# A change to a kernel

A Trainium2 kernel in Tile for eight cores. Each change is traced through the code before it is run; then its result is given, and at the end why.

## The inputs

From the reference program:

~~~python
kernel_name = 'mk_adj_resnorm_d2_adj_64_36567a'
def setup_float32(seed: int = 0):
    np.random.seed(seed)
    _w = jnp.asarray
    def _rec_inputs():
        import jax
        import jax.numpy as jnp
        _gk = jax.random.key(0)
        x = -0.0002928 + 1 * jax.random.normal(jax.random.fold_in(_gk, 1), (8, 2048, 64), jnp.float32)
        _w = (1.0 + jnp.arange(2048, dtype=jnp.float32)) ** -0.5
        _w = _w / _w.mean()
        _pij = jnp.clip(0.00390625 * _w[:, None] * _w[None, :], 0.0, 1.0)
        _a = jax.random.uniform(jax.random.fold_in(_gk, 2), (2048, 2048)) < _pij
        _a = jnp.logical_or(_a, jnp.swapaxes(_a, -1, -2))
        _a = jnp.logical_or(_a, jnp.eye(2048, dtype=bool))
        _af = _a.astype(jnp.float32)
        _af = _af / jnp.maximum(_af.sum(-1, keepdims=True), 1.0)
        adj = _af
        return x, adj
    x, adj = _rec_inputs()
    def _L0_gnn_setup():
        import jax, jax.numpy as jnp
        import numpy as np
        key = jax.random.key(0)
        ks = jax.random.split(key, 5)
        B, N, IN, OUT, K, D = (32, 2048, 64, 64, 3, 16)
        x = jax.random.normal(ks[0], (B, N, IN), dtype=jnp.float32)
        A = jax.random.uniform(ks[1], (N, N), dtype=jnp.float32)
        A = A / jnp.sum(A, axis=-1, keepdims=True)
        embedding = jax.random.normal(ks[2], (N, D), dtype=jnp.float32) * 0.3
        weight = jax.random.normal(ks[3], (D, K, IN, OUT), dtype=jnp.float32) * 0.1
        bias = jax.random.normal(ks[4], (D, OUT), dtype=jnp.float32) * 0.1
        return {'x': x, 'A': A, 'embedding': embedding, 'weight': weight, 'bias': bias}
    _L0_gnn_all = _L0_gnn_setup()
    _L0_gnn_in = {k: v for k, v in _L0_gnn_all.items() if k in ('embedding', 'weight', 'bias', )}
    del _L0_gnn_all
    def _L1_gnn_setup():
        import jax, jax.numpy as jnp
        import numpy as np
        CHEB_K = 3
        EMBED_DIM = 16
        DIM_IN = 64
        DIM_OUT = 64
        key = jax.random.key(0)
        k1, k2, k3, k4, k5 = jax.random.split(key, 5)
        B, N, C, D = (32, 2048, DIM_IN, EMBED_DIM)
        x = jax.random.normal(k1, (B, N, C), dtype=jnp.float32)
        node_embeddings = jax.random.normal(k2, (N, D), dtype=jnp.float32)
        lap = jax.random.normal(k3, (N, N), dtype=jnp.float32) / jnp.sqrt(jnp.float32(N))
        weights_pool = jax.random.normal(k4, (D, CHEB_K + 1, C, DIM_OUT), dtype=jnp.float32) * 0.05
        bias_pool = jax.random.normal(k5, (D, DIM_OUT), dtype=jnp.float32) * 0.05
        return {'x': x, 'node_embeddings': node_embeddings, 'lap': lap, 'weights_pool': weights_pool, 'bias_pool': bias_pool}
    _L1_gnn_all = _L1_gnn_setup()
    _L1_gnn_in = {k: v for k, v in _L1_gnn_all.items() if k in ('node_embeddings', 'weights_pool', 'bias_pool', )}
    del _L1_gnn_all
    return {
        "x": x,
        "adj": adj,
        "L0_gnn_embedding": _L0_gnn_in["embedding"],
        "L0_gnn_weight": _L0_gnn_in["weight"],
        "L0_gnn_bias": _L0_gnn_in["bias"],
        "L1_gnn_node_embeddings": _L1_gnn_in["node_embeddings"],
        "L1_gnn_weights_pool": _L1_gnn_in["weights_pool"],
        "L1_gnn_bias_pool": _L1_gnn_in["bias_pool"],
    }
def setup_inputs():
    return {k: jnp.asarray(v).astype(jnp.bfloat16) for k, v in setup_float32(0).items()}
~~~

## The kernel

This version passes the check below. Lines that stand in the diff are not repeated here, as marked.

~~~python
from concourse import mybir
import concourse.bass as bass
from concourse.masks import make_identity
BF = mybir.dt.bfloat16
F32 = mybir.dt.float32
ALU = mybir.AluOpType
AF = mybir.ActivationFunctionType
AX = mybir.AxisListType
GROUPS = [list(range(8))]
def input_shard_spec():
    return {}
class Kern:
    def __init__(self, tc, ins, outs, sb, ps):
        self.tc, self.nc, self.ins, self.out, self.sb, self.ps = tc, tc.nc, ins, outs[0], sb, ps
        self.flip = 0
    def evac(self, out, in_, scale=None, eng=None):
        nc = self.nc
        if eng is None:
            self.flip = (self.flip + 1) % 9
            eng = "s" if self.flip % 2 == 0 or self.flip == 1 else "v"
        if eng == "s":
            if scale is None:
                nc.scalar.copy(out, in_)
            else:
                nc.scalar.activation(out=out, in_=in_, func=AF.Copy, scale=scale)
        else:
            if scale is None:
                nc.vector.tensor_copy(out, in_)
            else:
                nc.vector.tensor_scalar(out=out, in0=in_, scalar1=scale, scalar2=None, op0=ALU.mult)
    def mm_bank(self):
        return self.ps.tile([128, 512], F32, name="mmb", tag="mm", bufs=4)
    def mm_bank_bf(self):
        return self.ps.tile([128, 1024], BF, name="mmt", tag="mm", bufs=4)
    def big_bank(self):
        return self.ps.tile([128, 512], F32, name="bigb", tag="big", bufs=4)
    def load(self):
        nc, sb, ins = self.nc, self.sb, self.ins
        pid = nc.sync.partition_id()
        own = bass.ds(pid * 2, 2)
        t = lambda shape, name, dt=BF: sb.tile(shape, dt, name=name)
        self.e_all = t([128, 16, 16], "e_all")
        self.e_own = [t([128, 2, 16], "e_own0"), t([128, 2, 16], "e_own1")]
        self.bias = [t([16, 64], "bias0"), t([16, 64], "bias1")]
# ... lines 45 to 91 stand in the diff
        nc.gpsimd.memset(self.XB[0][64:128, :, 0], 0.0)
        self.WA = [sb.tile([128, 128, 2, 64], BF, name="WA0", tag="WA"), None]
        self.WB = [t([128, 64, 2, 64], "WB0"), t([128, 128, 2, 64], "WB1")]
        self.AT = t([128, 16, 2, 128], "AT")
# ... lines 96 to 132 stand in the diff
                nc.tensor.transpose(
                    p[:, 128 * i : 128 * i + 128],
# ... lines 135 to 218 stand in the diff
        r = 64 + 32 * g
        ev = self.eT[0][r : r + 16].rearrange("p q (a j) -> p j q a", j=2)
        for k in range(4):
# ... lines 222 to 255 stand in the diff
            self.resid = [self.sb.tile([128, 128, 8], BF, name=f"resid{i}") for i in range(2)]
        for h in range(2):
            p = self.mm_bank_bf()
            for b in range(4):
                nc.tensor.transpose(p[:, 128 * b : 128 * b + 128], src(4 * h + b), self.ident[:])
            pv = p[:, 0:512].rearrange("p (b j) -> p b j", b=4)
            for q in range(2):
                self.evac(
                    self.XA[l][0:64, :, q, 4 * h : 4 * h + 4].rearrange("c j b -> c b j"),
                    pv[64 * q : 64 * q + 64], eng="s",
                )
            nc.vector.tensor_tensor(
                out=self.resid[l][:, :, 4 * h : 4 * h + 4].rearrange("p j b -> p b j"),
                in0=pv,
                in1=self.bT[l][:].unsqueeze(1).to_broadcast([128, 4, 128]),
                op=ALU.add,
            )
    def evac_T(self, dst, r0, h, pv, scale=None):
        for b2 in range(2):
            self.evac(
                dst[r0 : r0 + 64].rearrange("c j q (h k b) -> c h b k q j", h=2, k=2)[:, h, b2],
                pv[64 * b2 : 64 * b2 + 64], scale=scale, eng="sv"[b2],
            )
    def evac_T0(self, h, pv, scale):
        for jp in range(2):
            for b2 in range(2):
                self.evac(
                    self.XB[0][64 * jp : 64 * jp + 64, :, jp].rearrange("c a q (h k b) -> c h b k q a", h=2, k=2)[:, h, b2],
                    pv[64 * b2 : 64 * b2 + 64].rearrange("p k q (a j) -> p j k q a", j=2)[:, jp],
                    scale=scale, eng="sv"[b2],
                )
# ... lines 287 to 303 stand in the diff
            for k in range(2):
# ... lines 305 to 323 stand in the diff
            pv = p[:].rearrange("p (k q j) -> p k q j", k=2, q=2)
            for k in range(2):
                for t in range(16):
                    c0 = 256 * (t % 2) + 128 * k
                    nc.tensor.matmul(
# ... lines 329 to 338 stand in the diff
            nc.tensor.matmul(
                b[:], lhsT=self.ident[:],
                rhs=self.resid[l][:, 32 * k : 32 * k + 32].unsqueeze(2).to_broadcast([128, 32, 2, 8]),
                start=True, stop=False,
            )
            for j in range(32):
                J = 32 * k + j
                nc.tensor.matmul(
                    b[:, 16 * j : 16 * j + 16],
                    lhsT=self.WA[l][:, J].rearrange("p q o -> p (q o)"),
                    rhs=self.XA[l][:, J].rearrange("p q b -> p (q b)"),
# ... lines 350 to 356 stand in the diff
            n = 16 if l == 0 else 32
            w = 512 // n
            for j in range(n):
                J = n * k + j
                nc.tensor.matmul(
                    b[:, w * j : w * j + w],
                    lhsT=self.WB[l][:, J].rearrange("p q o -> p (q o)"),
                    rhs=self.XB[l][:, J].rearrange("p j q b -> p (j q b)" if l == 0 else "p q b -> p (q b)"),
                    start=False, stop=j == n - 1,
                )
            bv = b[:].rearrange("p (j q b) -> p q b j", q=2, b=8)
# ... lines 368 to 451 stand in the diff
~~~

## The check

Each version is built for the chip and then run in the instruction-level simulator with its race detector on. The run must end, and the outputs must be finite and agree with the reference within bounds. A version can fail by a data race, a semaphore race, a deadlock, NaN or inf, wrong values, a read of memory that it has not written, or a refusal by the build. The simulator fills memory that was never written with NaN and refuses most reads of bytes that still belong to an earlier tile. Tile gives a tile its slot at its first write; tiles of one tag take their slots in the order in which the code first writes them, while other ready work may be reordered; a deadlock over slots is found when the kernel is built.

## Change 1, to the kernel above

~~~diff
--- before.py
+++ after.py
@@ -45,47 +45,53 @@
         self.a_sb = sb.tile([128, 2, 2048], BF, name="a_sb", tag="apt")
         self.x_all = sb.tile([128, 8192], BF, name="x_all", tag="xall")
         self.xo = sb.tile([128, 8, 2, 64], BF, name="xo", tag="xo")
-        self.wraw = [sb.tile([128, 128, 64], BF, name="wraw0", tag="wr"), t([128, 128, 64], "wraw1")]
+        self.wr = t([128, 128, 64], "wr")
+        self.wrB = sb.tile([128, 128, 64], BF, name="wrB", tag="wrB")
         e0, e1 = ins["L0_gnn_embedding"], ins["L1_gnn_node_embeddings"]
-        for l in range(2):
-            nc.vector.memset(self.wraw[l][0:64, 64:128, :], 0.0)
-        nc.scalar.dma_start(out=self.e_all[:], in_=e1.rearrange("(j t) d -> j t d", t=16))
-        nc.sync.dma_start(out=self.e_own[0][:], in_=e0.rearrange("(j t) d -> j t d", t=16)[:, own, :])
-        nc.sync.dma_start(out=self.e_own[1][:], in_=e1.rearrange("(j t) d -> j t d", t=16)[:, own, :])
-        nc.sync.dma_start(out=self.a_sb[:], in_=ins["adj"].rearrange("(j t) m -> j t m", t=16)[:, own, :])
-        W0 = ins["L0_gnn_weight"]
-        W1 = ins["L1_gnn_weights_pool"]
-        for l, W in ((0, W0), (1, W1)):
-            f = W.rearrange("d k i o -> d (k i) o")
-            kb = 64 if l == 0 else 128
-            for g in range(2):
-                nc.scalar.dma_start(out=self.wraw[l][32 * g : 32 * g + 16], in_=f[:, 0:128, :])
-                nc.scalar.dma_start(out=self.wraw[l][32 * g + 16 : 32 * g + 32, 0:64], in_=f[:, 128:192, :])
-                nc.scalar.dma_start(out=self.wraw[l][64 + 32 * g : 80 + 32 * g, 0:kb], in_=f[:, 128 : 128 + kb, :])
-            if l == 0:
-                xv = self.x_all[:].rearrange("p (b f) -> p b f", b=8)
-                for h in range(2):
-                    nc.sync.dma_start(
-                        out=xv[:, 4 * h : 4 * h + 4],
-                        in_=ins["x"][4 * h : 4 * h + 4].rearrange("b (j t) c -> j b (t c)", t=16),
-                    )
-                nc.sync.dma_start(
-                    out=self.xo[:], in_=ins["x"].rearrange("b (j t) c -> j b t c", t=16)[:, :, own, :]
-                )
-                nc.scalar.dma_start(out=self.bias[0][:], in_=ins["L0_gnn_bias"][:, :])
-                nc.scalar.dma_start(out=self.bias[1][:], in_=ins["L1_gnn_bias_pool"][:, :])
-    def consts(self):
-        nc, sb = self.nc, self.sb
         self.ident = sb.tile([128, 128], BF, name="ident")
         make_identity(nc, self.ident[:])
-        self.cmat = sb.tile([128, 128], BF, name="cmat")
+        nc.gpsimd.memset(self.wr[:, 64:128, :], 0.0)
+        W0 = ins["L0_gnn_weight"].rearrange("d k i o -> d (k i) o")
+        W1 = ins["L1_gnn_weights_pool"].rearrange("d k i o -> d (k i) o")
+        xv = self.x_all[:].rearrange("p (b f) -> p b f", b=8)
+        nc.scalar.dma_start(out=self.e_all[:], in_=e1.rearrange("(j t) d -> j t d", t=16))
+        for l, n in ((0, "L0_gnn_bias"), (1, "L1_gnn_bias_pool")):
+            nc.scalar.dma_start(out=self.bias[l][:], in_=ins[n][:, :])
+        nc.sync.dma_start(out=self.e_own[1][:], in_=e1.rearrange("(j t) d -> j t d", t=16)[:, own, :])
+        nc.sync.dma_start(out=self.e_own[0][:], in_=e0.rearrange("(j t) d -> j t d", t=16)[:, own, :])
+        nc.sync.dma_start(out=self.a_sb[:], in_=ins["adj"].rearrange("(j t) m -> j t m", t=16)[:, own, :])
+        def x_half(h):
+            nc.sync.dma_start(
+                out=xv[:, 4 * h : 4 * h + 4],
+                in_=ins["x"][4 * h : 4 * h + 4].rearrange("b (j t) c -> j b (t c)", t=16),
+            )
+        x_half(0)
+        for g in range(2):
+            nc.sync.dma_start(out=self.wr[32 * g : 32 * g + 16], in_=W0[:, 0:128, :])
+            nc.sync.dma_start(out=self.wr[32 * g + 16 : 32 * g + 32, 0:64], in_=W0[:, 128:192, :])
+        x_half(1)
+        for g in range(2):
+            nc.sync.dma_start(out=self.wr[64 + 32 * g : 80 + 32 * g, 0:64], in_=W0[:, 128:192, :])
+        nc.sync.dma_start(
+            out=self.xo[:], in_=ins["x"].rearrange("b (j t) c -> j b t c", t=16)[:, :, own, :]
+        )
+        for g in range(4):
+            nc.sync.dma_start(out=self.wrB[32 * g : 32 * g + 16], in_=W1[:, 128:256, :])
+        self.W1 = W1
+    def load_W1A(self):
+        for g in range(4):
+            self.nc.sync.dma_start(out=self.wr[32 * g : 32 * g + 16], in_=self.W1[:, 0:128, :])
+            self.nc.sync.dma_start(out=self.wr[32 * g + 16 : 32 * g + 32, 0:64], in_=self.W1[:, 128:192, :])
+    def consts(self):
+        nc, sb = self.nc, self.sb
+        t = lambda shape, name, dt=BF: sb.tile(shape, dt, name=name)
+        self.cmat = t([128, 128], "cmat")
         nc.gpsimd.memset(self.cmat[:], 0.0)
         for q in range(2):
             nc.gpsimd.memset(self.cmat[64 * q : 64 * q + 64, 64 * q : 64 * q + 64], -1.0 / 64)
         nc.gpsimd.tensor_tensor(out=self.cmat[:], in0=self.cmat[:], in1=self.ident[:], op=ALU.add)
-        self.eps = sb.tile([128, 1], F32, name="eps")
+        self.eps = t([128, 1], "eps", F32)
         nc.vector.memset(self.eps[:], 1e-5)
-        t = lambda shape, name, dt=BF: sb.tile(shape, dt, name=name)
         self.XA = [sb.tile([128, 128, 2, 8], BF, name="XA0", tag="XA"), None]
         self.XB = [sb.tile([128, 64, 2, 2, 8], BF, name="XB0", tag="XB"), None]
         nc.gpsimd.memset(self.XB[0][0:64, :, 1], 0.0)
@@ -96,37 +102,32 @@
         self.eT = [t([128, 2, 128], "eT0"), t([128, 2, 128], "eT1")]
         self.eT_all = t([128, 2048], "eT_all")
         self.bT = [t([128, 128], "bT0"), t([128, 128], "bT1")]
-    def embed(self):
-        nc, sb = self.nc, self.sb
-        for l in range(2):
-            rep = sb.tile([128, 2, 4, 32], BF, name=f"erep{l}")
-            src = self.e_own[l][:].unsqueeze(2).to_broadcast([128, 2, 4, 16])
-            nc.vector.tensor_copy(rep[:, :, :, 0:16], src)
-            nc.vector.tensor_scalar(
-                out=rep[:, :, :, 16:32], in0=src, scalar1=-1.0, scalar2=None, op0=ALU.mult
-            )
-            p = self.mm_bank_bf()
-            for q in range(2):
-                nc.tensor.transpose(
-                    p[:, 128 * q : 128 * q + 128], rep[:, q].rearrange("p g d -> p (g d)"), self.ident[:]
-                )
-            self.evac(self.eT[l][:].rearrange("p q j -> p (q j)"), p[:, 0:256], eng="v")
-            p = self.mm_bank()
-            for q in range(2):
-                nc.tensor.matmul(
-                    p[64 * q : 64 * q + 64, 0:128],
-                    lhsT=self.bias[l][:],
-                    rhs=self.eT[l][0:16, q, :],
-                    start=True,
-                    stop=True,
-                    tile_position=(0, 64 * q),
-                )
-            self.evac(self.bT[l][:], p[:, 0:128], eng="v")
-        rep = sb.tile([128, 16, 4, 32], BF, name="erepall", tag="t1all")
-        nc.gpsimd.memset(rep[:], 0.0)
-        nc.vector.tensor_copy(
-            rep[:, :, :, 0:16], self.e_all[:].unsqueeze(2).to_broadcast([128, 16, 4, 16])
-        )
+    def embed_own(self, l):
+        nc, sb = self.nc, self.sb
+        rep = sb.tile([128, 2, 4, 32], BF, name=f"erep{l}")
+        src = self.e_own[l][:].unsqueeze(2).to_broadcast([128, 2, 4, 16])
+        nc.vector.tensor_copy(rep[:, :, :, 0:16], src)
+        nc.vector.tensor_scalar(out=rep[:, :, :, 16:32], in0=src, scalar1=-1.0, scalar2=None, op0=ALU.mult)
+        p = self.mm_bank_bf()
+        for q in range(2):
+            nc.tensor.transpose(
+                p[:, 128 * q : 128 * q + 128], rep[:, q].rearrange("p g d -> p (g d)"), self.ident[:]
+            )
+        self.evac(self.eT[l][:].rearrange("p q j -> p (q j)"), p[:, 0:256], eng="s")
+    def bias_T(self, l):
+        nc = self.nc
+        p = self.mm_bank()
+        for q in range(2):
+            nc.tensor.matmul(
+                p[64 * q : 64 * q + 64, 0:128],
+                lhsT=self.bias[l][:], rhs=self.eT[l][0:16, q, :],
+                start=True, stop=True, tile_position=(0, 64 * q),
+            )
+        self.evac(self.bT[l][:], p[:, 0:128], eng="v")
+    def embed_all(self):
+        nc, sb = self.nc, self.sb
+        rep = sb.tile([128, 16, 8, 16], BF, name="erepall", tag="t1all")
+        nc.vector.tensor_copy(rep[:], self.e_all[:].unsqueeze(2).to_broadcast([128, 16, 8, 16]))
         for half in range(2):
             p = self.mm_bank_bf()
             for i in range(8):
@@ -135,84 +136,72 @@
                     rep[:, 8 * half + i].rearrange("p g d -> p (g d)"),
                     self.ident[:],
                 )
-            self.evac(self.eT_all[:, 1024 * half : 1024 * half + 1024], p[:])
-    def transposed_slices(self, src, dst):
-        nc = self.nc
-        for t4 in range(4):
-            p = self.mm_bank_bf()
-            pv = p[:].rearrange("p (t q j) -> p t q j", t=4, q=2)
-            for tt in range(4):
-                for q in range(2):
-                    nc.tensor.transpose(pv[:, tt, q], src(q, 4 * t4 + tt), self.ident[:])
-            self.evac(dst[:, 4 * t4 : 4 * t4 + 4].rearrange("p t q j -> p (t q j)"), p[:])
-    def softmax_q(self, q):
-        nc, sb = self.nc, self.sb
-        if q == 0:
-            self.P = sb.tile([128, 2, 2048], BF, name="P", tag="P")
+            self.evac(self.eT_all[:, 1024 * half : 1024 * half + 1024], p[:], eng="vs"[half])
+    def transposed_slices(self, src, dst, t4, eng):
+        nc = self.nc
+        p = self.mm_bank_bf()
+        pv = p[:].rearrange("p (t q j) -> p t q j", t=4, q=2)
+        for tt in range(4):
+            for q in range(2):
+                nc.tensor.transpose(pv[:, tt, q], src(q, 4 * t4 + tt), self.ident[:])
+        self.evac(dst[:, 4 * t4 : 4 * t4 + 4].rearrange("p t q j -> p (t q j)"), p[:], eng=eng)
+    def softmax(self):
+        nc, sb = self.nc, self.sb
+        self.P = sb.tile([128, 2, 2048], BF, name="P", tag="P")
+        mx = sb.tile([128, 2, 5], F32, name="mx")
+        st = sb.tile([128, 2, 4], F32, name="smst")
+        nc.vector.memset(mx[:, :, 4:5], 0.0)
         banks = []
-        mx = sb.tile([128, 5], F32, name=f"mx{q}")
-        st = sb.tile([128, 4], F32, name=f"smst{q}")
-        nc.vector.memset(mx[:, 4:5], 0.0)
-        for g in range(4):
-            b = self.big_bank()
-            nc.tensor.matmul(
-                b[:],
-                lhsT=self.eT[1][32 * g : 32 * g + 16, q, :],
-                rhs=self.eT_all[32 * g : 32 * g + 16, 512 * g : 512 * g + 512],
-                start=True,
-                stop=True,
-                tile_position=(32 * g, 0),
-            )
-            banks.append(b)
-        for g in range(4):
-            nc.vector.reduce_max(out=mx[:, g : g + 1], in_=banks[g][:], axis=AX.X)
-        nc.vector.reduce_max(out=st[:, 0:1], in_=mx[:], axis=AX.X, negate=False)
-        nc.vector.tensor_scalar(out=st[:, 0:1], in0=st[:, 0:1], scalar1=-1.0, scalar2=None, op0=ALU.mult)
-        for g in range(4):
-            nc.scalar.activation(
-                out=self.P[:, q, 512 * g : 512 * g + 512], in_=banks[g][:], func=AF.Exp, bias=st[:, 0:1]
-            )
-        nc.scalar.activation(out=st[:, 1:2], in_=st[:, 0:1], func=AF.Exp)
-        nc.vector.tensor_scalar(
-            out=self.P[:, q], in0=self.P[:, q], scalar1=st[:, 1:2], scalar2=None,
-            op0=ALU.max, op1=ALU.add, accum_out=st[:, 2:3],
-        )
-        nc.vector.reciprocal(st[:, 3:4], st[:, 2:3])
-        nc.gpsimd.tensor_scalar(
-            out=self.P[:, q], in0=self.P[:, q], scalar1=st[:, 3:4], scalar2=None, op0=ALU.mult
-        )
-    def wgen_A(self, l, g, i):
+        for q in range(2):
+            for g in range(4):
+                b = self.big_bank() if q == 0 else self.mm_bank()
+                nc.tensor.matmul(
+                    b[:],
+                    lhsT=self.eT[1][32 * g : 32 * g + 16, q, :],
+                    rhs=self.eT_all[32 * g : 32 * g + 16, 512 * g : 512 * g + 512],
+                    start=True, stop=True, tile_position=(32 * g, 0),
+                )
+                banks.append(b)
+        for q in range(2):
+            for g in range(4):
+                nc.vector.reduce_max(out=mx[:, q, g : g + 1], in_=banks[4 * q + g][:], axis=AX.X)
+            nc.vector.reduce_max(out=st[:, q, 0:1], in_=mx[:, q], axis=AX.X)
+            nc.vector.tensor_scalar(
+                out=st[:, q, 0:1], in0=st[:, q, 0:1], scalar1=-1.0, scalar2=None, op0=ALU.mult
+            )
+            nc.scalar.activation(out=st[:, q, 1:2], in_=st[:, q, 0:1], func=AF.Exp)
+            for g in range(4):
+                nc.scalar.activation(
+                    out=self.P[:, q, 512 * g : 512 * g + 512], in_=banks[4 * q + g][:],
+                    func=AF.Exp, bias=st[:, q, 0:1],
+                )
+        self.st = st
+    def softmax_norm(self):
+        nc, st = self.nc, self.st
+        for q in range(2):
+            nc.vector.tensor_scalar(
+                out=self.P[:, q], in0=self.P[:, q], scalar1=st[:, q, 1:2], scalar2=None,
+                op0=ALU.max, op1=ALU.add, accum_out=st[:, q, 2:3],
+            )
+            nc.vector.reciprocal(st[:, q, 3:4], st[:, q, 2:3])
+            nc.gpsimd.tensor_scalar(
+                out=self.P[:, q], in0=self.P[:, q], scalar1=st[:, q, 3:4], scalar2=None, op0=ALU.mult
+            )
+    def wgen(self, l, raw, W, g, rows, o, eng):
         nc = self.nc
         b = self.big_bank()
-        o = 32 * g + 2 * i
         for k in range(2):
             nc.tensor.matmul(
                 b[:, 256 * k : 256 * k + 256],
-                lhsT=self.wraw[l][32 * g : 32 * g + 32, :, o + k],
-                rhs=self.eT[l][32 * g : 32 * g + 32].rearrange("p q j -> p (q j)"),
+                lhsT=raw[32 * g : 32 * g + rows, :, o + k],
+                rhs=self.eT[l][32 * g : 32 * g + rows].rearrange("p q j -> p (q j)"),
                 start=True, stop=True, tile_position=(32 * g, 0),
             )
         return lambda: self.evac(
-            self.WA[l][:, :, :, o : o + 2].rearrange("p j q o -> p o q j"),
-            b[:].rearrange("p (o q j) -> p o q j", o=2, q=2),
+            W[:, :, :, o : o + 2].rearrange("p j q o -> p o q j"),
+            b[:].rearrange("p (o q j) -> p o q j", o=2, q=2), eng=eng,
         )
-    def wgen_B1(self, g, i):
-        nc = self.nc
-        b = self.big_bank()
-        o = 32 * g + 2 * i
-        r = 64 + 32 * g
-        for k in range(2):
-            nc.tensor.matmul(
-                b[:, 256 * k : 256 * k + 256],
-                lhsT=self.wraw[1][r : r + 16, :, o + k],
-                rhs=self.eT[1][r : r + 16].rearrange("p q j -> p (q j)"),
-                start=True, stop=True, tile_position=(r, 0),
-            )
-        return lambda: self.evac(
-            self.WB[1][:, :, :, o : o + 2].rearrange("p j q o -> p o q j"),
-            b[:].rearrange("p (o q j) -> p o q j", o=2, q=2),
-        )
-    def wgen_B0(self, g, i):
+    def wgen_B0(self, g, i, eng):
         nc = self.nc
         b = self.big_bank()
         o = 32 * g + 4 * i
@@ -222,34 +211,31 @@
             for jp in range(2):
                 nc.tensor.matmul(
                     b[64 * jp : 64 * jp + 64, 128 * k : 128 * k + 128],
-                    lhsT=self.wraw[0][r : r + 16, 0:64, o + k],
+                    lhsT=self.wr[r : r + 16, 0:64, o + k],
                     rhs=ev[:, jp],
                     start=True, stop=True, tile_position=(r, 64 * jp),
                 )
         return lambda: self.evac(
             self.WB[0][:, :, :, o : o + 4].rearrange("p a q o -> p o q a"),
-            b[:].rearrange("p (o q a) -> p o q a", o=4, q=2),
+            b[:].rearrange("p (o q a) -> p o q a", o=4, q=2), eng=eng,
         )
-    def bursts(self, l):
-        out = []
-        def run(fs):
-            for e in [f() for f in fs]:
-                e()
-        if l == 0:
-            for i in range(0, 16, 2):
-                out.append(lambda i=i: run([lambda g=g, k=k: self.wgen_A(0, g, i + k) for k in range(2) for g in range(2)]))
-            for i in range(0, 8, 2):
-                out.append(lambda i=i: run([lambda g=g, k=k: self.wgen_B0(g, i + k) for k in range(2) for g in range(2)]))
+    def unit(self, kind, i):
+        if kind == "A0":
+            es = [self.wgen(0, self.wr, self.WA[0], g, 32, 32 * g + 4 * i + 2 * k, "sv"[g]) for k in range(2) for g in range(2)]
+        elif kind == "B0":
+            es = [self.wgen_B0(g, 2 * i + k, "sv"[g]) for k in range(2) for g in range(2)]
+        elif kind == "B1":
+            es = [self.wgen(1, self.wrB, self.WB[1], g, 16, 16 * g + 2 * i, "svsv"[g]) for g in range(4)]
         else:
-            for i in range(0, 16, 2):
-                out.append(lambda i=i: run([lambda g=g, k=k: self.wgen_B1(g, i + k) for k in range(2) for g in range(2)]))
-            for i in range(0, 16, 2):
-                out.append(lambda i=i: run([lambda g=g, k=k: self.wgen_A(1, g, i + k) for k in range(2) for g in range(2)]))
-        return out
-    def fill(self, n):
+            es = [self.wgen(1, self.wr, self.WA[1], g, 32, 16 * g + 2 * i, "svsv"[g]) for g in range(4)]
+        for e in es:
+            e()
+    def fill(self, n=1):
         for _ in range(n):
             if self.filler:
                 self.filler.pop(0)()
+    def units(self, kind, n0, n1):
+        return [lambda i=i: self.unit(kind, i) for i in range(n0, n1)]
     def own_inputs(self, l, src):
         nc = self.nc
         if l == 0:
@@ -287,17 +273,23 @@
     def natural(self, l, rhs):
         nc, tc, sb = self.nc, self.tc, self.sb
         t1 = sb.tile([128, 2, 2, 256], BF, name=f"t1own{l}", tag="t1own")
-        for h in range(2):
-            p = self.mm_bank()
-            for q in range(2):
-                for t in range(16):
-                    nc.tensor.matmul(
-                        p[:, 256 * q : 256 * q + 256], lhsT=self.AT[:, t, q], rhs=rhs(h, t),
-                        start=t == 0, stop=t == 15,
-                    )
-                self.evac(t1[:, h, q], p[:, 256 * q : 256 * q + 256], eng="sv"[q])
-                self.fill(1)
-        t1_all = self.gather(t1, "t1all")
+        every = sb.tile([128, 8, 2, 512], BF, name="t1all", tag="t1all")
+        with tc.collective(replica_groups=GROUPS, shared_outs=[every[:]], sems=2) as cc:
+            for h in range(2):
+                p = self.mm_bank()
+                for q in range(2):
+                    for t in range(16):
+                        nc.tensor.matmul(
+                            p[:, 256 * q : 256 * q + 256], lhsT=self.AT[:, t, q], rhs=rhs(h, t),
+                            start=t == 0, stop=t == 15,
+                        )
+                        if t == 7:
+                            self.fill()
+                    self.evac(t1[:, h, q], p[:, 256 * q : 256 * q + 256], eng="sv"[q])
+                    if q == 0:
+                        self.fill()
+                self.send(cc, every, t1, h)
+                self.fill()
         for h in range(2):
             p = self.mm_bank_bf()
             pv = p[:, 0:512].rearrange("p (k q j) -> p k q j", k=2, q=2)
@@ -305,19 +297,14 @@
                 for q in range(2):
                     nc.tensor.transpose(pv[:, k, q], t1[:, h, q, 128 * k : 128 * k + 128], self.ident[:])
             self.evac_T(self.XA[l], 64, h, pv)
-        return t1_all
-    def gather(self, mine, tag):
-        tc = self.tc
-        every = self.sb.tile([128, 8, 2, 512], BF, name=tag, tag=tag)
-        with tc.collective(replica_groups=GROUPS, shared_outs=[every[:]], sems=2) as cc:
-            for h in range(2):
-                inc = cc.remote_dma_broadcast_einops(
-                    every[:, :, h], mine[:, h].rearrange("p q f -> p (q f)"),
-                    remote_sem=cc.sems[h], repeat="R p f -> S p R f",
-                )
-                cc.wait_inc(cc.sems[h], inc, acquire=[every[:, :, h]])
         return every
-    def hop_T(self, every, right, done, fill=0):
+    def send(self, cc, every, mine, h):
+        inc = cc.remote_dma_broadcast_einops(
+            every[:, :, h], mine[:, h].rearrange("p q f -> p (q f)"),
+            remote_sem=cc.sems[h], repeat="R p f -> S p R f",
+        )
+        cc.wait_inc(cc.sems[h], inc, acquire=[every[:, :, h]])
+    def hop_T(self, every, right, done):
         nc = self.nc
         for h in range(2):
             p = self.mm_bank()
@@ -329,10 +316,15 @@
                         pv[:, k], lhsT=every[:, t // 2, h, c0 : c0 + 128], rhs=right[:, t],
                         start=t == 0, stop=t == 15,
                     )
-                self.fill(fill)
+                    if t == 7:
+                        self.fill()
+                if k == 0:
+                    self.fill()
             done(h, pv)
+            self.fill()
     def apply_ln(self, l, hop):
         nc, sb = self.nc, self.sb
+        hop()
         y = []
         for k in range(4):
             b = self.big_bank()
@@ -350,7 +342,6 @@
                     start=False, stop=False,
                 )
             y.append(b)
-        hop()
         yT = sb.tile([128, 8, 128], BF, name=f"yT{l}", tag="yT")
         for k in range(4):
             b = y[k]
@@ -368,84 +359,97 @@
             for q in range(2):
                 self.evac(yT[64 * q : 64 * q + 64, :, 32 * k : 32 * k + 32], bv[64 * q : 64 * q + 64, q], eng="sv"[q])
         res = sb.tile([128, 2, 2, 256], BF, name=f"xn{l}", tag="xn")
-        for h in range(2):
-            p = self.mm_bank()
-            for b in range(4):
-                nc.tensor.matmul(
-                    p[:, 128 * b : 128 * b + 128], lhsT=yT[:, 4 * h + b], rhs=self.cmat[:], start=True, stop=True
-                )
-            sq = sb.tile([128, 8, 64], BF, name=f"sq{l}{h}", tag=f"sq{h}")
-            ss = sb.tile([128, 3, 8], F32, name=f"ss{l}{h}")
-            pv = p[:].rearrange("p (a c) -> p a c", c=64)
-            nc.scalar.activation(out=sq[:], in_=pv, func=AF.Square)
-            nc.vector.reduce_sum(out=ss[:, 0], in_=sq[:], axis=AX.X)
-            nc.scalar.activation(out=ss[:, 1], in_=ss[:, 0], func=AF.Sqrt, scale=1.0 / 64, bias=self.eps[:])
-            nc.vector.reciprocal(ss[:, 2], ss[:, 1])
-            nc.vector.tensor_tensor(
-                out=res[:, h].rearrange("p q (b c) -> p b q c", b=4),
-                in0=p[:].rearrange("p (b q c) -> p b q c", b=4, q=2),
-                in1=ss[:, 2].rearrange("p (b q) -> p b q", b=4).unsqueeze(3).to_broadcast([128, 4, 2, 64]),
-                op=ALU.mult,
-            )
-        return res
+        every = sb.tile([128, 8, 2, 512], BF, name="xall", tag="xall")
+        with self.tc.collective(replica_groups=GROUPS, shared_outs=[every[:]], sems=2) as cc:
+            ps, ss = [], []
+            for h in range(2):
+                p = self.mm_bank()
+                for b in range(4):
+                    nc.tensor.matmul(
+                        p[:, 128 * b : 128 * b + 128], lhsT=yT[:, 4 * h + b], rhs=self.cmat[:], start=True, stop=True
+                    )
+                sq = sb.tile([128, 8, 64], BF, name=f"sq{l}{h}", tag=f"sq{h}")
+                s_ = sb.tile([128, 3, 8], F32, name=f"ss{l}{h}")
+                nc.scalar.activation(out=sq[:], in_=p[:].rearrange("p (a c) -> p a c", c=64), func=AF.Square)
+                nc.vector.reduce_sum(out=s_[:, 0], in_=sq[:], axis=AX.X)
+                nc.scalar.activation(out=s_[:, 1], in_=s_[:, 0], func=AF.Sqrt, scale=1.0 / 64, bias=self.eps[:])
+                ps.append(p)
+                ss.append(s_)
+            for h in range(2):
+                nc.vector.reciprocal(ss[h][:, 2], ss[h][:, 1])
+                nc.vector.tensor_tensor(
+                    out=res[:, h].rearrange("p q (b c) -> p b q c", b=4),
+                    in0=ps[h][:].rearrange("p (b q c) -> p b q c", b=4, q=2),
+                    in1=ss[h][:, 2].rearrange("p (b q) -> p b q", b=4).unsqueeze(3).to_broadcast([128, 4, 2, 64]),
+                    op=ALU.mult,
+                )
+                self.send(cc, every, res, h)
+        return res, every
     def run(self):
         nc, sb = self.nc, self.sb
         self.load()
         self.consts()
-        self.embed()
-        self.filler = self.bursts(0)
-        self.softmax_q(0)
-        self.fill(2)
-        self.softmax_q(1)
-        self.fill(2)
-        self.transposed_slices(lambda q, t: self.a_sb[:, q, t::16], self.AT)
+        E = mybir.EngineType
+        with self.tc.manual_schedule(engines={E.PE, E.Activation, E.DVE, E.Pool, E.SP}):
+            self.body()
+    def body(self):
+        nc, sb = self.nc, self.sb
+        self.embed_own(1)
+        self.embed_all()
+        self.embed_own(0)
+        self.softmax()
+        for t4 in range(4):
+            self.transposed_slices(lambda q, t: self.a_sb[:, q, t::16], self.AT, t4, "sv"[t4 % 2])
+        self.softmax_norm()
+        nc.scalar.activation(out=self.eps_junk(), in_=self.eps[:], func=AF.Sqrt)
+        for l in range(2):
+            self.bias_T(l)
+        xv = self.x_all[:].rearrange("p (b t c) -> p b t c", b=8, t=16)
+        self.filler = self.units("A0", 0, 8) + self.units("B0", 0, 4)
+        t1 = self.natural(0, lambda h, t: xv[:, 4 * h : 4 * h + 4, t, :])
         self.own_inputs(0, lambda b: self.xo[:, b].rearrange("p q c -> p (q c)"))
-        xv = self.x_all[:].rearrange("p (b t c) -> p b t c", b=8, t=16)
-        t1 = self.natural(0, lambda h, t: xv[:, 4 * h : 4 * h + 4, t, :])
-        self.fill(99)
-        self.filler = self.bursts(1)[:8]
-        self.fill(3)
-        self.apply0(t1)
-    def apply0(self, t1):
-        sb = self.sb
+        self.PT = sb.tile([128, 16, 2, 128], BF, name="PT", tag="apt")
+        PTs = [
+            lambda t4=t4: self.transposed_slices(
+                lambda q, t: self.P[:, q, 128 * t : 128 * t + 128], self.PT, t4, "sv"[t4 % 2]
+            )
+            for t4 in range(4)
+        ]
+        self.filler.append(self.load_W1A)
+        self.filler += PTs[0:2] + self.units("B1", 0, 2)
         hop0 = lambda: self.hop_T(t1, self.AT, lambda h, pv: self.evac_T0(h, pv, 2.0))
-        xn = self.apply_ln(0, hop0)
+        xn, x1 = self.apply_ln(0, hop0)
         self.XA[1] = sb.tile([128, 128, 2, 8], BF, name="XA1", tag="XA")
         self.XB[1] = sb.tile([128, 128, 2, 8], BF, name="XB1", tag="XB")
         self.WA[1] = sb.tile([128, 128, 2, 64], BF, name="WA1", tag="WA")
-        self.filler += self.bursts(1)[8:]
-        x1 = self.gather(xn, "xall")
-        self.fill(4)
-        xc = self.sb.tile([128, 8, 2, 64], BF, name="xc", tag="xo")
+        self.filler += PTs[2:] + self.units("B1", 2, 8)
+        self.fill(6)
+        self.filler += self.units("A1", 0, 8)
+        t1 = self.natural(1, lambda h, t: x1[:, t // 2, h, 256 * (t % 2) : 256 * (t % 2) + 256])
+        xc = sb.tile([128, 8, 2, 64], BF, name="xc", tag="xo")
         for h in range(2):
-            self.nc.gpsimd.tensor_copy(
+            nc.gpsimd.tensor_copy(
                 xc[:, 4 * h : 4 * h + 4].rearrange("p b q c -> p q b c"),
                 xn[:, h].rearrange("p q (b c) -> p q b c", b=4),
             )
+        self.hop_T(x1, self.PT, lambda h, pv: self.evac_T(self.XB[1], 64, h, pv))
         self.own_inputs(1, lambda b: xc[:, b].rearrange("p q c -> p (q c)"))
-        self.PT = sb.tile([128, 16, 2, 128], BF, name="PT", tag="apt")
-        self.transposed_slices(lambda q, t: self.P[:, q, 128 * t : 128 * t + 128], self.PT)
-        t1 = self.natural(1, lambda h, t: x1[:, t // 2, h, 256 * (t % 2) : 256 * (t % 2) + 256])
-        self.hop_T(x1, self.PT, lambda h, pv: self.evac_T(self.XB[1], 64, h, pv), fill=2)
         self.fill(99)
         hop1 = lambda: self.hop_T(t1, self.AT, lambda h, pv: self.evac_T(self.XB[1], 0, h, pv, 2.0))
-        xn = self.apply_ln(1, hop1)
-        every = self.gather(xn, "xall")
-        nc, sb = self.nc, self.sb
+        xn, every = self.apply_ln(1, hop1)
         for h in range(2):
-            o = sb.tile([128, 4, 16, 64], BF, name=f"ost{h}", tag=["P", "wr"][h])
-            nc.vector.tensor_copy(
-                o[:].rearrange("p b (R q) c -> p R q b c", q=2)[:, :, 0],
-                every[:, :, h].rearrange("p R (q b c) -> p R q b c", q=2, b=4)[:, :, 0],
-            )
-            nc.gpsimd.tensor_copy(
-                o[:].rearrange("p b (R q) c -> p R q b c", q=2)[:, :, 1],
-                every[:, :, h].rearrange("p R (q b c) -> p R q b c", q=2, b=4)[:, :, 1],
-            )
+            o = sb.tile([128, 4, 16, 64], BF, name=f"ost{h}", tag=["P", "wrB"][h])
+            for q, e in ((0, nc.vector), (1, nc.gpsimd)):
+                e.tensor_copy(
+                    o[:].rearrange("p b (R q) c -> p R q b c", q=2)[:, :, q],
+                    every[:, :, h].rearrange("p R (q b c) -> p R q b c", q=2, b=4)[:, :, q],
+                )
             nc.sync.dma_start(
                 out=self.out[4 * h : 4 * h + 4].rearrange("b (j t) c -> j b (t c)", t=16),
                 in_=o[:].rearrange("p b t c -> p b (t c)"),
             )
+    def eps_junk(self):
+        return self.sb.tile([128, 1], F32, name="junk")[:]
 def kernel(tc, ins, outs):
     with tc.sbuf_pool(name="sb", bufs=1) as sb, tc.psum_pool(name="ps", bufs=1) as ps:
         Kern(tc, ins, outs, sb, ps).run()
~~~

### Trace

1. Hunks in order.
   - `load`: `wraw` pair becomes `wr` (own tag) and `wrB`; DMAs are regrouped; `ident` moves up.
   - `load_W1A` refills `wr`; `consts` changes only names.
   - `embed` splits in three; `erepall` becomes [128,16,8,16].
   - `softmax` takes 4 "big" and 4 "mm" banks; `softmax_norm` is separate.
   - `wgen`, `wgen_B0` and `unit` carry explicit engines; `fill` and `units` are new.
   - `natural` opens the collective before its matmuls and `apply_ln` before its layer norm; `send` replaces `gather`.
   - `hop_T` fills inside accumulations; `hop()` moves before `y`.
   - `run`/`body` use `manual_schedule` and reorder; `junk` is new; `ost1` takes tag "wrB".

2. Is every byte of `wr` written before it is read? `memset(self.wr[:, 64:128, :])` covers all partitions. W0 then fills 0:16 and 32:48 fully, 16:32 and 48:64 in 0:64, and 64:80 and 96:112 in 0:64. A0 reads rows 0:32 and 32:64 over 128 columns: written, with zeros in 64:128 of the negative rows. B0 reads rows 64:80 and 96:112, `0:64`: written. Rows 80:96 are not yet read. `load_W1A` writes 32g..32g+16 fully and 32g+16..32g+32 in 0:64, g=0..3. A1 reads 32 rows per g; columns 64:128 of rows 16, 48, 80 and 112 onward still hold the memset's zeros. Closed by that memset.

3. Does `wrB` match? Rows 32g..32g+16 take `W1[:, 128:256, :]`, 128 wide out of 256. B1 passes `rows=16`, so rows 16:32 of each group stay unread. `eT[1][32g:32g+16]` is the positive copy, since `rep[:, :, :, 0:16]` sits there for all four g. K=16 at row 96 with M=128 is legal; softmax used the same position.

4. Are all output columns generated? A0: o = 32g+4i+2k, i 0..7, k 0..1: g=0 gives 0,2,...,30; g=1 gives 32..62, two columns each. B0: index 2i+k runs 0..7, o = 32g+4·index, 0..28 and 32..60, four each. B1 and A1: o = 16g+2i, i 0..7: 0..14, 16..30, 32..46, 48..62. All 64 are covered once.

5. Are the fillers popped before their consumers? In `natural`, each h pops at t==7 twice, once after q==0 and once after send: 4, so 8 in all. `natural(0)` takes A0 0..7. `hop_T` pops 4 per h, 8 in all: B0 0..3, `load_W1A`, PT0, PT1, B1[0]. `y` and the WB[0] matmuls come later, because `hop()` now stands first. B1[1] remains. Then PT2, PT3 and B1 2..7 make nine; `fill(6)` takes B1[1], PT2, PT3, B1 2,3,4. `natural(1)` takes B1 5,6,7 and A1 0..4; `hop_T(x1, self.PT...)` takes A1 5..7. PT is complete before that hop reads it, and `self.fill(99)` catches any rest.

6. Can `load_W1A` overwrite W0 data still in use? It is popped after B0[3], so every A0 and B0 matmul precedes it in code. Tile adds the write-after-read wait on `wr`. The sync queue waits on matmuls that need nothing from it any more. A1 comes later and waits for the DMA.

7. Does a fill at `t == 7` damage the open sum in `p`? The Trainium skill's PSUM page says a starting matmul clears written-bits over its whole 2 KiB bank and quadrants. `p` is an "mm" tile; units write "big" tiles; PT writes another "mm" tile. No live tiles share a bank, so the 8th partial sum survives. Within `p`, the q=0 group ends at t=15 before q=1's start. The evacuation of q=0 against q=1's writes is in one bank, which Tile serialises.

8. Do banks run out? `unit` opens four "big" tiles, then evacuates all four. `apply_ln` holds four "big" tiles in `y`; with `hop()` earlier, no fill stands between `y.append(b)` and their evacuation. Softmax opens big 0..3 and mm 0..3; the preceding four mm tiles (embed_own(1), two in embed_all, embed_own(0)) are evacuated by earlier instructions. The exps that release the eight need only earlier maxima. `apply_ln` keeps two "mm" tiles in `ps`. The total of 4+4 is the eight banks.

9. Do different row tiles meet in one bank? The PSUM page warns of this. In `wgen`, both k writes use (32g, 0); each g has its own tile, and a slot passes on only after its evacuation. In `wgen_B0`, r is one row tile and `64 * jp` selects columns. No meeting is found.

10. Softmax values: `mx[:, :, 4:5]` is zeroed, columns 0..3 are written per q, and then `mx[:, q]` is reduced over 5. `st[:, q, 1:2]` = exp(-m) comes before the exps but after the negation. `softmax_norm` uses slots 1, 2, 3, each written first. The tensors match the old mathematics. `erepall` rows 32g..32g+16 of `eT_all` hold copy 2g of the embedding: correct, and rows between are finite copies.

11. Slots with one buffer. "t1all": `erepall`'s readers are transposes before natural(0); t1all0's readers end in hop0. "xall": `x_all` is read by natural(0), `x1` by natural(1) and `hop_T`; both precede the next `every`. "apt": `a_sb` is fully transposed before PT's first write in hop0. "XA"/"XB"/"WA": layer 1's first writes follow apply_ln(0). "xo": `xc` comes after own_inputs(0). "P" ends at PT3, "wrB" at B1[7], "xn" at `xc`. `XA[1]` and `WA[1]` are assigned before A1 runs; B1[0] needs only `WB[1]`, which exists already. `ost1` is 8 KiB inside wrB's 16 KiB. The space change is only the tiny statistics and `junk`.

12. Could the collective hang under fixed order? Each h sends and then waits on its own `cc.sems[h]`. Send 0 on every core depends on work before it in code, so wait 0 can be met everywhere; send 1 then follows. The matmuls of h=1 need no data gathered by their own collective, so even a queue that blocks at wait 0 forms no circle. The two sends never share a semaphore inside a collective. `acquire=[every[:, :, h]]` covers exactly what `hop_T` reads. How the builder places ready signals inside `manual_schedule` is unprinted, and the Trainium skill does not say.

13. Is the last new reordering sound? `own_inputs(0)` after natural(0) writes XA[0][0:64] and `resid`, both before `y`; `bias_T` precedes it. `own_inputs(1)` precedes apply_ln(1). XB[1][64:] comes from `hop_T(x1)` and [0:64] from hop1, which now runs before the `y` and WB matmuls. `own` is used only on sync DMAs, where `pid` lives. `junk` is written from `eps` and never read. PSUM operands stay on scalar and vector.

14. Weighing: no fault is met on the printed lines. The riskiest new access is the refill of `wr` by `load_W1A` under W0's readers, closed by `self.filler.append(self.load_W1A)` behind all A0 and B0 units. What is left is the unprinted interplay of the collective and `manual_schedule`. The forecast is that the version passes.

Verdict before the run: it passes the check (chance of passing: 82 in 100).

### Result

The version passed the check.

## Why change 1 passed

A near version deadlocked:

~~~text
concourse.bass_interp.DeadlockException: Deadlock detected!
Tile bigb_678 (needed by I-679, InstMatmult from kernel.py::212) is waiting for a slot of tag 'big' of pool 'ps' (bufs=4); all of that tag's slots are held by bigb_533, bigb_567, bigb_601, bigb_635.
If the tiles on a line above must be live at the same time, raise bufs= for their tag or give some of them another tag.
Core 0, ins I-680, InstMatmult from kernel.py::212 deadlocked waiting for instruction I-679, InstMatmult from kernel.py::212 to start in instruction I-680
Core 0, ins I-681, InstMatmult from kernel.py::212 deadlocked waiting for instruction I-679, InstMatmult from kernel.py::212 to start in instruction I-681
[cut]
~~~

From that version to this one:

~~~diff
--- before.py
+++ after.py
@@ -325,4 +325,5 @@
     def apply_ln(self, l, hop):
         nc, sb = self.nc, self.sb
+        hop()
         y = []
         for k in range(4):
@@ -342,5 +343,4 @@
                 )
             y.append(b)
-        hop()
         yT = sb.tile([128, 8, 128], BF, name=f"yT{l}", tag="yT")
         for k in range(4):
~~~

The place most likely to break is tag "big", which has `bufs=4`. `apply_ln` keeps four "big" tiles in `y`, freed only after the WB matmuls and the evacuations through `bv`. `hop_T` now calls `self.fill()` inside its loops, and a filler unit such as `unit("B0", i)` opens four "big" tiles of its own before evacuating any.

This version runs `hop()` before `y = []`, so the eight pops of hop0 (four per h) finish asking for "big" slots before `y` takes all four. No fill stands between `y.append(b)` and those evacuations.

The near version ran `hop()` after the `y` loop. Its message says bigb_678 waits while bigb_533, bigb_567, bigb_601 and bigb_635 hold the tag. Those numbers are 34 apart, which fits one tile plus 33 matmuls each, so they are the four `y` banks; 669 to 677 then fit hop0's "mm" tile and its eight matmuls up to `t == 7`. Line 212, by the hunk header `+211,31`, is the matmul of `wgen_B0`, and B0 heads the filler list then. The WB matmuls that would free `y` need what hop0 and the B0 units produce. That closes the circle.

The kernel before change 1 also ran `hop()` after `y`, but its hop0 used the default `fill=0` and popped nothing. The rule comes from the message: a tile waits while all slots of its tag are held.

On a chip. No chip run of this version is shown, and a pass in the simulator leaves that open.

The trace in hindsight. Step 8 decided it: "with `hop()` earlier, no fill stands between `y.append(b)` and their evacuation". Step 5's pop counts hold on recount: 8 in `natural(0)`, 8 in hop0, then nine entries of which `fill(6)` takes six.

Step 12 is false in "Each h sends and then waits on its own `cc.sems[h]`": by default `cc.wait_inc` executes nothing and holds no engine; later accesses to `every[:, :, h]` wait. Its conclusion stands. Its open doubt, the collective inside `manual_schedule`, rested on unprinted builder behaviour; the pass settles it for this build and simulation only.

Step 1 is false in "`fill` and `units` are new": the kernel before change 1 already had `def fill(self, n)`, which only gains the default `n=1`; nothing later rests on it.

Step 14 ranked the `wr` refill as riskiest, although the near run shows the `hop()` order was the fragile place.

To carry over. When filler work that opens tiles is put inside a routine, check every call of that routine for tiles of the same tag still held by the caller, and count them against `bufs`. Here `hop()` had to finish before `y` took all four "big" slots.
